# A change to a kernel

A Trainium2 kernel in Tile for eight cores. Each change is traced through the code before it is run; then its result is given, and at the end why.

## The inputs

From the reference program:

~~~python
kernel_name = 'mk_decoder_postln_d1_seqx_r4_c6a8c0'
~~~

The reference program's inputs, by name, type and shape, before any split over the cores:

~~~text
x: bfloat16 [16, 128, 256]
ctx_1024: bfloat16 [16, 128, 256]
L0_attn_w_q: bfloat16 [256, 1024]
L0_attn_w_k: bfloat16 [256, 1024]
L0_attn_w_v: bfloat16 [256, 1024]
L0_attn_w_o: bfloat16 [1024, 256]
L0_xattn_Wq: bfloat16 [256, 1024]
L0_xattn_Wk: bfloat16 [256, 1024]
L0_xattn_Wv: bfloat16 [256, 1024]
L0_xattn_Wo: bfloat16 [1024, 256]
L0_ffn_router_kernel_DE: bfloat16 [256, 8]
L0_ffn_kernel_gating_EDF: bfloat16 [8, 256, 512]
L0_ffn_kernel_up_EDF: bfloat16 [8, 256, 512]
L0_ffn_kernel_down_EFD: bfloat16 [8, 512, 256]
~~~

## The kernel

This version passes the check below. Lines that stand in the diff are not repeated here, as marked.

~~~python
import ml_dtypes
import numpy as np
from concourse import mybir
from concourse.libnrt import get_dma_mask_from_physical, logical_to_physical_core_id, PhysicalAddress
BF = mybir.dt.bfloat16
HF = mybir.dt.float16
F32 = mybir.dt.float32
ALU = mybir.AluOpType
# ... lines 9 to 14 stand in the diff
    pos = np.arange(128)
    cls = (pos // 64) * 4 + pos % 4
    ok = (cls[:, None] // 4 == cls[None] // 4) | (cls[:, None] % 4 == cls[None] % 4)
    onehot = (np.arange(8)[:, None] == cls[None]).astype(np.float32)
    dis = np.zeros((8, 128), np.float32)
    for c in range(8):
        rep = np.where(cls == c)[0][0]
        dis[c] = np.where(ok[rep], 0.0, -BIG)
    ident = np.eye(128, dtype=np.float32)
    nm = np.zeros((128, 128), np.float32)
    ma = np.zeros((128, 128), np.float32)
    sel = np.zeros((128, 8, 128), np.float32)
    for base in (0, 64):
        nm[:, base + 16 : base + 24] = dis.T
        ma[base + 16 : base + 24] = dis
        for p in range(8):
            sel[base + p, p] = -1.0
            sel[base + 16 : base + 24, p] = onehot
    head = np.concatenate([ident, nm, ma], axis=1)
    return head.astype(ml_dtypes.bfloat16), sel.reshape(128, 1024).astype(ml_dtypes.bfloat16)
def kernel(tc, ins, outs):
    nc = tc.nc
    out = outs[0]
    head_np, sel_np = _consts()
    head_d = nc.inline_tensor(head_np, name="c_head")
    sel_d = nc.inline_tensor(sel_np, name="c_sel")
# ... lines 41 to 51 stand in the diff
        sel = pool.tile([128, 8, 128], BF, name="sel")
        wq = pool.tile([128, 2, 1024], BF, name="wq")
        wk = pool.tile([128, 2, 1024], BF, name="wk")
        wv = pool.tile([128, 2, 1024], BF, name="wv")
        wo = pool.tile([128, 8, 256], BF, name="wo")
        xwq = pool.tile([128, 2, 1024], BF, name="xwq")
        xwk = pool.tile([128, 2, 1024], BF, name="xwk")
        xwv = pool.tile([128, 2, 1024], BF, name="xwv")
        xwo = pool.tile([128, 8, 256], BF, name="xwo")
        wr = pool.tile([128, 2, 8], BF, name="wr")
        wg = [pool.tile([128, 2, 512], BF, name=f"wg{e}") for e in range(8)]
        wu = [pool.tile([128, 2, 512], BF, name=f"wu{e}") for e in range(8)]
        wd = [pool.tile([128, 4, 256], BF, name=f"wd{e}") for e in range(8)]
        def kview(name, h=None):
            a = ins[name]
            a = a[:, :] if h is None else a[:, h * 512 : (h + 1) * 512]
            return a.rearrange("(k p) n -> p k n", p=128)
        nc.sync.dma_start(out=x_sb[:], in_=ins["x"][:, :, :].rearrange("b t d -> t b d"))
        nc.scalar.dma_start(out=head[:], in_=head_d[:])
        for h in range(2):
            s = slice(h * 512, (h + 1) * 512)
            nc.sync.dma_start(out=wq[:, :, s], in_=kview("L0_attn_w_q", h))
            nc.sync.dma_start(out=wk[:, :, s], in_=kview("L0_attn_w_k", h))
            if h == 0:
                nc.sync.dma_start(out=sel[:], in_=sel_d[:].rearrange("p (a b) -> p a b", a=8))
            nc.sync.dma_start(out=wv[:, :, s], in_=kview("L0_attn_w_v", h))
        nc.sync.dma_start(out=c_sb[:], in_=ins["ctx_1024"][:, :, :].rearrange("b t d -> t b d"))
        nc.sync.dma_start(out=wo[:], in_=ins["L0_attn_w_o"][:, :].rearrange("(c p) n -> p c n", p=128))
        nc.sync.dma_start(out=xwk[:], in_=kview("L0_xattn_Wk"))
        nc.sync.dma_start(out=xwq[:], in_=kview("L0_xattn_Wq"))
        nc.sync.dma_start(out=xwv[:], in_=kview("L0_xattn_Wv"))
        nc.sync.dma_start(out=xwo[:], in_=ins["L0_xattn_Wo"][:, :].rearrange("(c p) n -> p c n", p=128))
        nc.sync.dma_start(out=wr[:], in_=ins["L0_ffn_router_kernel_DE"][:, :].rearrange("(k p) n -> p k n", p=128))
        for e in range(8):
            nc.sync.dma_start(out=wg[e][:], in_=ins["L0_ffn_kernel_gating_EDF"][e, :, :].rearrange("(k p) n -> p k n", p=128))
            nc.sync.dma_start(out=wu[e][:], in_=ins["L0_ffn_kernel_up_EDF"][e, :, :].rearrange("(k p) n -> p k n", p=128))
            nc.sync.dma_start(out=wd[e][:], in_=ins["L0_ffn_kernel_down_EFD"][e, :, :].rearrange("(c p) n -> p c n", p=128))
        identb = head[:, 0:128]
        nm0 = head[:, 128:256]
        ma = head[:, 256:384]
        identh = pool.tile([128, 128], HF, name="identh")
        nc.vector.tensor_copy(identh[:], identb)
        half = pool.tile([128, 1], F32, name="half")
        nc.gpsimd.memset(half[:], -0.5)
        nms = {}
        for a in range(2):
            for b in range(2):
                for g in range(2):
                    t = pool.tile([128, 128], BF, name=f"nm{a}{b}{g}")
                    nms[a, b, g] = t
                    if a == 0:
                        nc.gpsimd.tensor_copy(t[:], nm0)
                    else:
                        nc.gpsimd.memset(t[:], 0.0)
        every = pool.tile([128, 2, 7, 256], BF, name="every")
# ... lines 107 to 117 stand in the diff
        for a in range(2):
            nc.gpsimd.memset(va[a][:, :, :, 64:65], 1.0)
        srcT = [pool.tile([128, 2, 256], BF, name=f"srcT{a}") for a in range(2)]
        o_sb = {}
        oT = {}
        for a in range(2):
# ... lines 124 to 130 stand in the diff
        x2h = [pool.tile([128, 256], HF, name=f"x2h{b}") for b in range(2)]
        x2l = [pool.tile([128, 256], HF, name=f"x2l{b}") for b in range(2)]
        x2T = [pool.tile([128, 2, 2, 128], HF, name=f"x2T{b}") for b in range(2)]
# ... lines 134 to 401 stand in the diff
                rank = arm.logical % 8
                root = logical_to_physical_core_id(arm.logical - rank, arm.node_id_4)
                if rank:
                    pa = PhysicalAddress.from_phys(root, node_id=arm.node_id_4)
                    for b in range(2):
                        cc.remote_dma(
                            every[:, b, rank - 1, :], mine[b][:], remote_sem=cc.sems[b],
                            pid=pa.pnc, routing_id=pa.rid,
                            dma_engine_mask=get_dma_mask_from_physical(me, root),
                        )
                else:
                    cc.wait_entry_barrier(synchronizes=[every[:]])
                    total = 0
                    for r in range(1, 8):
                        p = logical_to_physical_core_id(arm.logical + r, arm.node_id_4)
                        total += bin(get_dma_mask_from_physical(p, int(arm) % 128)).count("1")
                    for b in range(2):
                        cc.wait_inc(cc.sems[b], total, acquire=[every[:, b]])
        for b in range(2):
            nc.sync.dma_start(out=out[b, :, :], in_=mine[b][:])
        for b in range(2):
            nc.sync.dma_start(
                out=out[:, :, :].rearrange("(r b) t d -> b t r d", b=2)[b, :, 1:8, :], in_=every[:, b],
            )
~~~

## The check

Each version is built for the chip and then run in the instruction-level simulator with its race detector on. The run must end, and the outputs must be finite and agree with the reference within bounds. A version can fail by a data race, a semaphore race, a deadlock, NaN or inf, wrong values, a read of memory that it has not written, or a refusal by the build. The simulator fills memory that was never written with NaN and refuses most reads of bytes that still belong to an earlier tile. Tile gives a tile its slot at its first write; tiles of one tag take their slots in the order in which the code first writes them, while other ready work may be reordered; a deadlock over slots is found when the kernel is built. The race detector takes semaphore waits and drains, with what follows from them, as order. Queue order serves between TensorE's matmuls and transposes, except in the row-tile case below; on another engine it does not order a compute instruction's write after an earlier compute instruction's read, whatever the distance. It also counts as data races, when nothing orders them, two engines on one PSUM bank and 32-partition quadrant, reads included; two matmuls from different row tiles of one tiling mode into one bank and quadrant; and two Pool instructions in which different Q7 cores both read or both write the same 16 partitions, the cores being counted from each operand's start partition. A wait on an engine's compute instruction covers its earlier compute instructions. Most reads of SBUF or PSUM bytes last written under another tensor's name are refused, padding included.

## Change 1, to the kernel above

~~~diff
--- before.py
+++ after.py
@@ -9,6 +9,41 @@
 ACTF = mybir.ActivationFunctionType
 BIG = 1.0e30
 SHARD = ("core_a", "core_b", "hbm")
+ORDER = """
+tin 0@P0; tinE 0@D; Q 2@P0; Q 0@P1; QE 2@A; K 0 0@P2; QE 0@A; K 0 2@P0; KE 0 0@A; KE 0 2@A; V 0 0 0@P1;
+S 0 1 0@P02; VE 0 0 0@A; Q 6@P3; M 0 1 0 1@D; Q 4@P1; M 0 1 0 0@D; QE 6@A; K 0 6@P2; QE 4@A; T 0 1 0@P0;
+K 0 4@P3; KE 0 6@A; TE 0 1 0@D; V 0 1 1@P0; KE 0 4@A; S 0 0 0@P21; VE 0 1 1@A; S 0 0 1@P34; M 0 0 0 1@D;
+S 0 1 1@P05; M 0 0 1 1@D; V 0 1 0@P1; M 0 1 1 0@D; ST 0 1 0@P46; VE 0 1 0@A; M 0 1 1 1@D; tin 1@P0;
+X 0 1 0 0@A; M 0 0 0 0@D; T 0 1 1@P5; V 0 0 1@P1; X 0 1 0 1@A; TE 0 1 1@D; tinE 1@D; T 0 0 0@P2;
+ST 0 1 1@P54; VE 0 0 1@A; TE 0 0 0@D; M 0 0 1 0@D; ST 0 0 0@P20; X 0 1 1 0@A; T 0 0 1@P3; X 0 1 1 1@A;
+AV 0 1 0@P16; TE 0 0 1@D; K 1 4@P5; X 0 0 0 0@A; N 0 1 0@D; AV 0 1 1@P43; X 0 0 0 1@A; ST 0 0 1@P27;
+KE 1 4@A; N 0 1 1@D; AV 0 0 0@P16; X 0 0 1 1@A; OT 0 1 0@P5; N 0 0 0@D; X 0 0 1 0@A; OT 0 1 1@P3; K 1 6@P7;
+OTE 0 1 1@A; AV 0 0 1@P24; OTE 0 1 0@D; KE 1 6@A; OT 0 0 0@P3; N 0 0 1@D; O 0 1@P5; OTE 0 0 0@A; OT 0 0 1@P2;
+LN 0 1@D; K 1 0@P4; OTE 0 0 1@A; V 1 0 1@P3; KE 1 0@A; PW 0 1@G; O 0 0@P2; VE 1 0 1@A; HI 0 1@D; LO 0 1@A;
+X1T 1@P3; K 1 2@P4; LN 0 0@D; X1E 1@A; LOS 0 1@G; XQ 1 0@P3; KE 1 2@A; PW 0 0@G; XQ 1 4@P5; XQE 1 0@A;
+HI 0 0@D; V 1 1 0@P4; XQE 1 4@A; X1T 0@P3; LO 0 0@A; S 1 1 0@P71; VE 1 1 0@D; S 1 1 1@P56; X1E 0@A;
+LOS 0 0@D; V 1 0 0@P2; M 1 1 1 0@D; XQ 0 0@P3; VE 1 0 0@A; M 1 1 0 1@D; V 1 1 1@P5; XQE 0 0@A; M 1 1 1 1@D;
+XQ 0 4@P1; VE 1 1 1@A; M 1 1 0 0@D; S 1 0 0@P32; XQE 0 4@A; T 1 1 1@P5; M 1 0 0 1@D; T 1 1 0@P7; TE 1 1 1@A;
+S 1 0 1@P16; TE 1 1 0@A; M 1 0 0 0@D; ST 1 1 1@P54; ST 1 1 0@P27; M 1 0 1 1@D; X 1 1 1 0@A; T 1 0 0@P3;
+X 1 1 1 1@A; M 1 0 1 0@D; X 1 1 0 1@A; TE 1 0 0@D; AV 1 1 1@P46; T 1 0 1@P3; X 1 1 0 0@A; ST 1 0 0@P15;
+N 1 1 1@D; TE 1 0 1@A; AV 1 1 0@P27; X 1 0 0 1@A; ST 1 0 1@P30; N 1 1 0@D; X 1 0 0 0@A; OT 1 1 1@P5;
+X 1 0 1 0@A; AV 1 0 0@P14; OTE 1 1 1@D; X 1 0 1 1@A; OT 1 1 0@P2; N 1 0 0@D; OTE 1 1 0@A; AV 1 0 1@P05;
+O 1 1@P2; N 1 0 1@D; OT 1 0 1@P0; LN 1 1@D; OT 1 0 0@P5; OTE 1 0 1@A; OTE 1 0 0@D; PW 1 1@G; O 1 0@P5;
+HI 1 1@D; LO 1 1@A; X2T 1 0@P0; LN 1 0@D; Y 1@P1; LOS 1 1@G; X2E 1 0@A; GG 1 4@P0; PW 1 0@G; GG 1 2@P2;
+SI 1 4@A; HI 1 0@D; X2T 1 1@P4; GG 1 0@P3; SI 1 2@A; X2E 1 1@D; LO 1 0@A; GG 1 5@P0; SI 1 0@A; R 1@P2;
+LOS 1 0@D; GG 1 1@P5; SI 1 5@A; R1 1@D; X2T 0 1@P3; GG 1 3@P4; SI 1 1@A; X2E 0 1@D; R2 1@A; X2T 0 0@P3;
+GG 1 7@P5; SI 1 3@A; X2E 0 0@D; R2b 1@D; GG 0 1@P3; SI 1 7@A; R 0@P4; GG 0 5@P2; SI 0 1@A; R1 0@D; R3 1@A;
+GG 0 7@P5; SI 0 5@A; R3b 1@D; GG 0 6@P4; R2 0@A; SI 0 7@A; R2b 0@D; WR 1 1@P2; SI 0 6@A; WR 1 0@P3;
+GG 0 2@P5; WRE 1 1@D; WRE 1 0@A; GG 0 4@P4; SI 0 2@A; XW 1 2@D; XW 1 3@G; GG 0 0@P2; XW 1 0@D; R3 0@A;
+SI 0 4@A; XW 1 1@D; XW 1 6@G; GU 1 0@P5; XW 1 7@D; SI 0 0@A; XW 1 5@D; GU 1 1@P4; R3b 0@D; GU 1 5@P2;
+XW 1 4@D; MU 1 1@D; WR 0 0@P3; GU 1 4@P0; WRE 0 0@A; MU 1 5@D; GU 1 2@P4; XW 0 1@G; XW 0 0@D; GG 0 3@P2;
+XW 0 3@D; MU 1 2@D; GU 0 0@P3; SI 0 3@A; XW 0 2@D; GU 0 1@P7; MU 0 0@D; GU 0 2@P2; MU 1 4@D; DD 1 2@P;
+MU 1 0@D; DD 1 4@P; MU 0 2@D; DD 1 1@P; MU 0 1@D; GU 1 3@P5; WR 0 1@P2; MU 1 3@D; GU 0 3@P7; WRE 0 1@A;
+GU 1 7@P0; MU 0 3@D; XW 0 7@G; DD 1 3@P; XW 0 4@D; XW 0 6@D; GG 1 6@P7; XW 0 5@D; MU 1 7@D; GU 0 7@P2;
+SI 1 6@A; GU 0 5@P5; MU 0 7@D; GU 1 6@P7; MU 0 5@D; GU 0 4@P2; MU 1 6@D; GU 0 6@P5; MU 0 4@D; DD 1 6@P;
+MU 0 6@D; DD 1 7@P; Y 0@P2; DD 0 7@P; DD 0 2@P; DD 0 3@P; DD 0 6@P; DD 0 5@P; DD 0 1@P; DD 0 4@P; DD 0 0@P;
+DD 1 5@P; FL 0@D; DD 1 0@P; FP 0@G; FL 1@D; FM 0@D; FP 1@G; FM 1@D;
+"""
 def input_shard_spec():
     return {"x": (SHARD, None, None), "ctx_1024": (SHARD, None, None)}
 def _consts():
@@ -41,11 +76,8 @@
     import contextlib
     with contextlib.ExitStack() as st:
         pool = st.enter_context(tc.sbuf_pool(name="main", bufs=1))
-        work = st.enter_context(tc.sbuf_pool(name="work", bufs=3))
-        psF = st.enter_context(tc.psum_pool(name="psF", bufs=7))
-        psY = st.enter_context(tc.psum_pool(name="psY", bufs=1))
-        def bank(shape, dt=F32):
-            return psF.tile(shape, dt, name="bank")
+        ring = st.enter_context(tc.sbuf_pool(name="ring", bufs=1))
+        psF = st.enter_context(tc.psum_pool(name="psF", bufs=1))
         x_sb = pool.tile([128, 2, 256], BF, name="x_sb")
         c_sb = pool.tile([128, 2, 256], BF, name="c_sb")
         head = pool.tile([128, 384], BF, name="head")
@@ -107,11 +139,13 @@
         nc.gpsimd.memset(every[:], 0.0)
         warm = pool.tile([128, 512], BF, name="warm")
         nc.vector.memset(warm[:], 0.0)
-        def evac(dst, src, dve=False):
-            if dve:
+        def evac(eng, dst, src):
+            if eng == "D":
                 nc.vector.tensor_copy(dst, src)
             else:
                 nc.scalar.copy(dst, src)
+        def two(eng):
+            return nc.vector if eng == "D" else nc.gpsimd
         qT = [pool.tile([128, 8, 256], HF, name=f"qT{a}") for a in range(2)]
         kT = [pool.tile([128, 8, 256], HF, name=f"kT{a}") for a in range(2)]
         va = [pool.tile([128, 2, 16, 65], HF, name=f"va{a}") for a in range(2)]
@@ -124,7 +158,6 @@
             for b in range(2):
                 o_sb[a, b] = pool.tile([128, 8, 2, 64], HF, name=f"osb{a}{b}")
                 oT[a, b] = pool.tile([128, 8, 128], HF, name=f"oT{a}{b}")
-        x1f = [pool.tile([128, 256], F32, name=f"x1f{b}") for b in range(2)]
         x1h = [pool.tile([128, 256], HF, name=f"x1h{b}") for b in range(2)]
         x1l = [pool.tile([128, 256], HF, name=f"x1l{b}") for b in range(2)]
         x1T = [pool.tile([128, 2, 128], HF, name=f"x1T{b}") for b in range(2)]
@@ -134,268 +167,307 @@
         w8 = [pool.tile([128, 8], BF, name=f"w8{b}") for b in range(2)]
         wrep = [pool.tile([128, 8, 128], BF, name=f"wrep{b}") for b in range(2)]
         mine = [pool.tile([128, 256], BF, name=f"mine{b}") for b in range(2)]
-        Wq, Wk, Wv, Wo = (wq, xwq), (wk, xwk), (wv, xwv), (wo, xwo)
-        mts, pts, keep = {}, {}, {}
-        def tin(a, src):
-            ps = bank([128, 2, 2, 128], BF)
-            for k in range(2):
-                for b in range(2):
-                    nc.tensor.transpose(ps[:, k, b, :], src[:, b, k * 128 : (k + 1) * 128], identb)
-            nc.vector.tensor_copy(srcT[a][:], ps[:].rearrange("p k b t -> p k (b t)"))
-        def proj(dst, w, a, c, dve=False):
-            ps = bank([128, 2, 256])
-            for j in range(2):
+        Wk, Wv, Wo = (wk, xwk), (wv, xwv), (wo, xwo)
+        hi = (x1h, x2h)
+        lo = (x1l, x2l)
+        srcs = (x_sb, c_sb)
+        ps = {}
+        sb = {}
+        count = {}
+        spare = {}
+        def fresh(shape, dt, kind):
+            n = count[kind] = count.get(kind, -1) + 1
+            return pool.tile(shape, dt, name=f"{kind}{n}")
+        def slot(shape, dt, kind, key):
+            if spare.get(kind):
+                name = spare[kind].pop(0)
+            else:
+                n = count[kind] = count.get(kind, -1) + 1
+                name = f"{kind}{n}"
+            held[key] = (kind, name)
+            sb[key] = pool.tile(shape, dt, name=name)
+            return sb[key]
+        def last(key):
+            kind, name = held.pop(key)
+            spare.setdefault(kind, []).append(name)
+            return sb[key]
+        held = {}
+        class Ops:
+            def tin(self, bk, eng, a):
+                p = ps["tin", a] = bk([128, 2, 2, 128], BF)
+                for k in range(2):
+                    for b in range(2):
+                        nc.tensor.transpose(p[:, k, b, :], srcs[a][:, b, k * 128 : (k + 1) * 128], identb)
+            def tinE(self, bk, eng, a):
+                evac(eng, srcT[a][:], ps["tin", a][:].rearrange("p k b t -> p k (b t)"))
+            def proj(self, bk, w, a, c):
+                p = bk([128, 2, 256])
+                for j in range(2):
+                    for k in range(2):
+                        nc.tensor.matmul(
+                            p[:, j, :], w[:, k, (c + j) * 128 : (c + j + 1) * 128], srcT[a][:, k, :],
+                            start=(k == 0), stop=(k == 1),
+                        )
+                return p
+            def Q(self, bk, eng, c):
+                ps["q", c] = self.proj(bk, wq, 0, c)
+            def QE(self, bk, eng, c):
+                evac(eng, qT[0][:, c : c + 2, :], ps["q", c][:])
+            def K(self, bk, eng, a, c):
+                ps["k", a, c] = self.proj(bk, Wk[a], a, c)
+            def KE(self, bk, eng, a, c):
+                evac(eng, kT[a][:, c : c + 2, :], ps["k", a, c][:])
+            def V(self, bk, eng, a, b, h):
+                p = ps["v", a, b, h] = bk([128, 8, 64])
                 for k in range(2):
                     nc.tensor.matmul(
-                        ps[:, j, :], w[:, k, (c + j) * 128 : (c + j + 1) * 128], srcT[a][:, k, :],
-                        start=(k == 0), stop=(k == 1),
+                        p[:].rearrange("p a b -> p (a b)"), srcT[a][:, k, b * 128 : (b + 1) * 128],
+                        Wv[a][:, k, h * 512 : (h + 1) * 512], start=(k == 0), stop=(k == 1),
                     )
-            evac(dst[:, c : c + 2, :], ps[:], dve)
-        def Q(c, dve=False):
-            proj(qT[0], wq, 0, c, dve)
-        def K(a, c, dve=False):
-            proj(kT[a], Wk[a], a, c, dve)
-        def XQ(b, c, dve=False):
-            ps = bank([128, 4, 128])
-            for j in range(4):
+            def VE(self, bk, eng, a, b, h):
+                evac(eng, va[a][:, b, h * 8 : (h + 1) * 8, 0:64], ps["v", a, b, h][:])
+            def X1T(self, bk, eng, b):
+                p = ps["x1", b] = bk([128, 2, 128], HF)
                 for k in range(2):
-                    nc.tensor.matmul(
-                        ps[:, j, :], xwq[:, k, (c + j) * 128 : (c + j + 1) * 128], x1T[b][:, k, :],
-                        start=(k == 0), stop=(k == 1),
-                    )
-            evac(qT[1][:, c : c + 4, b * 128 : (b + 1) * 128], ps[:], dve)
-        def V(a, b, h, dve=False):
-            ps = bank([128, 8, 64])
-            for k in range(2):
-                nc.tensor.matmul(
-                    ps[:].rearrange("p a b -> p (a b)"), srcT[a][:, k, b * 128 : (b + 1) * 128],
-                    Wv[a][:, k, h * 512 : (h + 1) * 512], start=(k == 0), stop=(k == 1),
-                )
-            evac(va[a][:, b, h * 8 : (h + 1) * 8, 0:64], ps[:], dve)
-        def S(a, b, g):
-            ts = slice(b * 128, (b + 1) * 128)
-            nm = nms[a, b, g]
-            pss = [bank([128, 4, 128]) for _ in range(2)]
-            if a == 0:
-                for par in range(2):
-                    r = slice(par * 64, par * 64 + 64)
-                    nc.tensor.matmul(pss[par][:], ma[r, :], sel[r, 0:4, :], start=True, stop=False)
-            for j in range(4):
-                for par in range(2):
-                    r = slice(par * 64, par * 64 + 64)
-                    nc.tensor.matmul(
-                        pss[par][:, j, :], qT[a][r, g * 4 + j, ts], kT[a][r, g * 4 + j, ts],
-                        start=(a == 1), stop=(a == 1 or j == 3),
-                    )
-            for par in range(2):
-                nc.vector.tensor_reduce(
-                    nm[:, par * 64 + g * 4 : par * 64 + g * 4 + 4], pss[par][:],
-                    axis=mybir.AxisListType.X, op=ALU.max,
-                )
-        def T(a, b, g):
-            pt = bank([128, 128], BF)
-            nc.tensor.transpose(pt[:], nms[a, b, g][:], identb)
-            mt = work.tile([128, 128], BF, name="mt")
-            nc.vector.tensor_copy(mt[:], pt[:])
-            mts[a, b, g] = mt
-        def ST(a, b, g):
-            ts = slice(b * 128, (b + 1) * 128)
-            mt = mts[a, b, g]
-            pss = [bank([128, 4, 128]) for _ in range(2)]
-            for j in range(4):
-                for acc in range(2):
+                    nc.tensor.transpose(p[:, k, :], x1h[b][:, k * 128 : (k + 1) * 128], identh[:])
+            def X1E(self, bk, eng, b):
+                evac(eng, x1T[b][:], ps["x1", b][:])
+            def XQ(self, bk, eng, b, c):
+                p = ps["xq", b, c] = bk([128, 4, 128])
+                for j in range(4):
+                    for k in range(2):
+                        nc.tensor.matmul(
+                            p[:, j, :], xwq[:, k, (c + j) * 128 : (c + j + 1) * 128], x1T[b][:, k, :],
+                            start=(k == 0), stop=(k == 1),
+                        )
+            def XQE(self, bk, eng, b, c):
+                evac(eng, qT[1][:, c : c + 4, b * 128 : (b + 1) * 128], ps["xq", b, c][:])
+            def S(self, bk, eng, a, b, g):
+                ts = slice(b * 128, (b + 1) * 128)
+                p = ps["s", a, b, g] = [bk([128, 4, 128]) for _ in range(2)]
+                if a == 0:
                     for par in range(2):
                         r = slice(par * 64, par * 64 + 64)
-                        if acc == 0:
-                            nc.tensor.matmul(
-                                pss[par][:, j, :], kT[a][r, g * 4 + j, ts], qT[a][r, g * 4 + j, ts],
-                                start=True, stop=False,
-                            )
-                        else:
-                            nc.tensor.matmul(
-                                pss[par][:, j, :], sel[r, g * 4 + j, :], mt[r, :], start=False, stop=True,
-                            )
-            pts[a, b, g] = []
-            for par in range(2):
-                pT = work.tile([128, 4, 128], HF, name=f"pT{par}")
-                nc.scalar.activation(pT[:], pss[par][:], ACTF.Exp, scale=0.125)
-                pts[a, b, g].append(pT)
-        def AV(a, b, g):
-            pT = pts[a, b, g]
-            p1 = bank([128, 65])
-            po = bank([128, 7, 65])
-            rc = work.tile([128, 8, 1], F32, name="rc")
-            ov = o_sb[a, b][:, g * 4 : g * 4 + 4, :, :].rearrange("p j a c -> p (j a) c")
-            for h in (7, 0, 1, 2, 3, 4, 5, 6):
-                dst = po[:, h, :] if h < 7 else p1[:]
-                nc.tensor.matmul(dst, pT[h % 2][:, h // 2, :], va[a][:, b, g * 8 + h, :], start=True, stop=True)
-            nc.vector.reciprocal(rc[:, 7], p1[:, 64:65])
-            nc.vector.tensor_scalar_mul(ov[:, 7], p1[:, 0:64], rc[:, 7])
-            nc.vector.reciprocal(rc[:, 0:7], po[:, :, 64:65])
-            nc.vector.tensor_tensor(
-                ov[:, 0:7], po[:, :, 0:64], rc[:, 0:7].broadcast_to([128, 7, 64]), op=ALU.mult,
-            )
-        def OT(a, b, g, dve=False):
-            ps = bank([128, 4, 128], HF)
-            for j in range(4):
-                nc.tensor.transpose(
-                    ps[:, j, :], o_sb[a, b][:, g * 4 + j, :, :].rearrange("p a c -> p (a c)"), identh[:]
-                )
-            evac(oT[a, b][:, g * 4 : g * 4 + 4, :], ps[:], dve)
-        def stats(xr):
-            bs = work.tile([128, 6], F32, name="bs")
-            nc.vector.bn_stats(bs[:], xr)
-            mv = work.tile([128, 2], F32, name="mv")
-            nc.vector.bn_aggr(mv[:], bs[:])
-            ve = work.tile([128, 1], F32, name="ve")
-            nc.vector.tensor_scalar_add(ve[:], mv[:, 1:2], 1e-5)
-            rs = work.tile([128, 1], F32, name="rs")
-            nc.gpsimd.tensor_tensor(rs[:], ve[:], half[:], op=ALU.pow)
-            return mv, rs
-        def O(a, b):
-            ps = bank([128, 256])
-            if a == 0:
-                nc.tensor.matmul(ps[:], identb, x_sb[:, b, :], start=True, stop=False)
-            else:
-                nc.tensor.matmul(ps[:], identh[:], x1h[b][:], start=True, stop=False)
-                nc.tensor.matmul(ps[:], identh[:], x1l[b][:], start=False, stop=False)
-            for c in range(8):
-                nc.tensor.matmul(ps[:], oT[a, b][:, c, :], Wo[a][:, c, :], start=False, stop=(c == 7))
-            mv, rs = stats(ps[:])
-            hi = (x1h, x2h)[a][b]
-            nc.vector.tensor_scalar(hi[:], ps[:], mv[:, 0:1], rs[:], op0=ALU.subtract, op1=ALU.mult)
-            nb = work.tile([128, 1], F32, name="nb")
-            nc.vector.scalar_tensor_tensor(nb[:], mv[:, 0:1], -1.0, rs[:], op0=ALU.mult, op1=ALU.mult)
-            keep[a, b] = (ps, rs, nb)
-        def LO(a, b):
-            ps, rs, nb = keep[a, b]
-            xf = work.tile([128, 256], F32, name="xf")
-            nc.scalar.activation(xf[:], ps[:], ACTF.Identity, scale=rs[:], bias=nb[:])
-            hi = (x1h, x2h)[a][b]
-            lo = (x1l, x2l)[a][b]
-            eng = nc.gpsimd if a == 0 else nc.vector
-            eng.tensor_tensor(lo[:], xf[:], hi[:], op=ALU.subtract)
-        def X1T(b):
-            ps = bank([128, 2, 128], HF)
-            for k in range(2):
-                nc.tensor.transpose(ps[:, k, :], x1h[b][:, k * 128 : (k + 1) * 128], identh[:])
-            nc.vector.tensor_copy(x1T[b][:], ps[:])
-        def X2T(b, i):
-            ps = bank([128, 2, 128], HF)
-            src = (x2h, x2l)[i][b]
-            for k in range(2):
-                nc.tensor.transpose(ps[:, k, :], src[:, k * 128 : (k + 1) * 128], identh[:])
-            evac(x2T[b][:, i], ps[:], i == 0)
-        def R(b):
-            pl = bank([128, 8])
-            n = 0
-            for i in range(2):
+                        nc.tensor.matmul(p[par][:], ma[r, :], sel[r, 0:4, :], start=True, stop=False)
+                for j in range(4):
+                    for par in range(2):
+                        r = slice(par * 64, par * 64 + 64)
+                        nc.tensor.matmul(
+                            p[par][:, j, :], qT[a][r, g * 4 + j, ts], kT[a][r, g * 4 + j, ts],
+                            start=(a == 1), stop=(a == 1 or j == 3),
+                        )
+            def M(self, bk, eng, a, b, g, par):
+                nc.vector.tensor_reduce(
+                    nms[a, b, g][:, par * 64 + g * 4 : par * 64 + g * 4 + 4], ps["s", a, b, g][par][:],
+                    axis=mybir.AxisListType.X, op=ALU.max,
+                )
+            def T(self, bk, eng, a, b, g):
+                p = ps["t", a, b, g] = bk([128, 128], BF)
+                nc.tensor.transpose(p[:], nms[a, b, g][:], identb)
+            def TE(self, bk, eng, a, b, g):
+                mt = sb["mt", a, b, g] = fresh([128, 128], BF, "mt")
+                evac(eng, mt[:], ps["t", a, b, g][:])
+            def ST(self, bk, eng, a, b, g):
+                ts = slice(b * 128, (b + 1) * 128)
+                mt = sb["mt", a, b, g]
+                p = ps["st", a, b, g] = [bk([128, 4, 128]) for _ in range(2)]
+                for j in range(4):
+                    for acc in range(2):
+                        for par in range(2):
+                            r = slice(par * 64, par * 64 + 64)
+                            if acc == 0:
+                                nc.tensor.matmul(
+                                    p[par][:, j, :], kT[a][r, g * 4 + j, ts], qT[a][r, g * 4 + j, ts],
+                                    start=True, stop=False,
+                                )
+                            else:
+                                nc.tensor.matmul(
+                                    p[par][:, j, :], sel[r, g * 4 + j, :], mt[r, :], start=False, stop=True,
+                                )
+            def X(self, bk, eng, a, b, g, par):
+                pT = slot([128, 4, 128], HF, "pT", ("p", a, b, g, par))
+                nc.scalar.activation(pT[:], ps["st", a, b, g][par][:], ACTF.Exp, scale=0.125)
+            def AV(self, bk, eng, a, b, g):
+                p1 = bk([128, 65])
+                po = bk([128, 7, 65])
+                ps["av", a, b, g] = (p1, po)
+                for h in (7, 0, 1, 2, 3, 4, 5, 6):
+                    nc.tensor.matmul(
+                        po[:, h, :] if h < 7 else p1[:], sb["p", a, b, g, h % 2][:, h // 2, :],
+                        va[a][:, b, g * 8 + h, :], start=True, stop=True,
+                    )
+                for par in range(2):
+                    last(("p", a, b, g, par))
+            def N(self, bk, eng, a, b, g):
+                p1, po = ps["av", a, b, g]
+                rc = fresh([128, 8, 1], F32, "rc")
+                ov = o_sb[a, b][:, g * 4 : g * 4 + 4, :, :].rearrange("p j a c -> p (j a) c")
+                nc.vector.reciprocal(rc[:, 7], p1[:, 64:65])
+                nc.vector.reciprocal(rc[:, 0:7], po[:, :, 64:65])
+                nc.vector.tensor_scalar_mul(ov[:, 7], p1[:, 0:64], rc[:, 7])
+                nc.vector.tensor_tensor(
+                    ov[:, 0:7], po[:, :, 0:64], rc[:, 0:7].broadcast_to([128, 7, 64]), op=ALU.mult,
+                )
+            def OT(self, bk, eng, a, b, g):
+                p = ps["ot", a, b, g] = bk([128, 4, 128], HF)
+                for j in range(4):
+                    nc.tensor.transpose(
+                        p[:, j, :], o_sb[a, b][:, g * 4 + j, :, :].rearrange("p a c -> p (a c)"), identh[:]
+                    )
+            def OTE(self, bk, eng, a, b, g):
+                evac(eng, oT[a, b][:, g * 4 : g * 4 + 4, :], ps["ot", a, b, g][:])
+            def O(self, bk, eng, a, b):
+                p = ps["o", a, b] = bk([128, 256])
+                if a == 0:
+                    nc.tensor.matmul(p[:], identb, x_sb[:, b, :], start=True, stop=False)
+                else:
+                    nc.tensor.matmul(p[:], identh[:], x1h[b][:], start=True, stop=False)
+                    nc.tensor.matmul(p[:], identh[:], x1l[b][:], start=False, stop=False)
+                for c in range(8):
+                    nc.tensor.matmul(p[:], oT[a, b][:, c, :], Wo[a][:, c, :], start=False, stop=(c == 7))
+            def stats(self, key, x):
+                bs = fresh([128, 6], F32, "bs")
+                nc.vector.bn_stats(bs[:], x)
+                mv = sb["mv", key] = fresh([128, 2], F32, "mv")
+                nc.vector.bn_aggr(mv[:], bs[:])
+                ve = sb["ve", key] = fresh([128, 1], F32, "ve")
+                nc.vector.tensor_scalar_add(ve[:], mv[:, 1:2], 1e-5)
+            def rstd(self, key):
+                rs = sb["rs", key] = fresh([128, 1], F32, "rs")
+                nc.gpsimd.tensor_tensor(rs[:], sb["ve", key][:], half[:], op=ALU.pow)
+            def LN(self, bk, eng, a, b):
+                self.stats((a, b), ps["o", a, b][:])
+            def PW(self, bk, eng, a, b):
+                self.rstd((a, b))
+            def HI(self, bk, eng, a, b):
+                mv, rs = sb["mv", (a, b)], sb["rs", (a, b)]
+                nc.vector.tensor_scalar(
+                    hi[a][b][:], ps["o", a, b][:], mv[:, 0:1], rs[:], op0=ALU.subtract, op1=ALU.mult
+                )
+                nb = sb["nb", a, b] = fresh([128, 1], F32, "nb")
+                nc.vector.scalar_tensor_tensor(nb[:], mv[:, 0:1], -1.0, rs[:], op0=ALU.mult, op1=ALU.mult)
+            def LO(self, bk, eng, a, b):
+                xf = sb["xf", a, b] = fresh([128, 256], F32, "xf")
+                nc.scalar.activation(
+                    xf[:], ps["o", a, b][:], ACTF.Identity, scale=sb["rs", (a, b)][:], bias=sb["nb", a, b][:]
+                )
+            def LOS(self, bk, eng, a, b):
+                two(eng).tensor_tensor(lo[a][b][:], sb["xf", a, b][:], hi[a][b][:], op=ALU.subtract)
+            def X2T(self, bk, eng, b, i):
+                p = ps["x2", b, i] = bk([128, 2, 128], HF)
+                src = (x2h, x2l)[i][b]
                 for k in range(2):
-                    nc.tensor.matmul(pl[:], x2T[b][:, i, k, :], wr[:, k, :], start=(n == 0), stop=(n == 3))
-                    n += 1
-            lg = work.tile([128, 8], F32, name="lg")
-            nc.vector.tensor_copy(lg[:], pl[:])
-            m8 = work.tile([128, 8], F32, name="m8")
-            nc.vector.max(m8[:], lg[:])
-            ngm = work.tile([128, 1], F32, name="ngm")
-            nc.vector.tensor_scalar_mul(ngm[:], m8[:, 0:1], -0.5)
-            keep["r", b] = (lg, m8, ngm)
-        def R2(b):
-            lg, m8, ngm = keep["r", b]
-            th = work.tile([128, 8], F32, name="th")
-            nc.scalar.activation(th[:], m8[:], ACTF.Tanh, scale=0.5, bias=ngm[:])
-            om = work.tile([128, 8], F32, name="om")
-            nc.vector.tensor_scalar(om[:], th[:], -1.0, 1.0, op0=ALU.mult, op1=ALU.add)
-            nc.vector.reciprocal(om[:], om[:])
-            pr = work.tile([128, 8], F32, name="pr")
-            se = work.tile([128, 1], F32, name="se")
-            nc.vector.scalar_tensor_tensor(pr[:], th[:], 1.0, om[:], op0=ALU.add, op1=ALU.mult, accum_out=se[:])
-            nc.vector.reciprocal(se[:], se[:])
-            z = work.tile([128, 1], F32, name="z")
-            nc.vector.tensor_scalar(z[:], pr[:, 1:2], -1.0, 1.0, op0=ALU.mult, op1=ALU.add)
-            nc.vector.tensor_tensor(z[:], z[:], se[:], op=ALU.mult)
-            keep["z", b] = z
-        def R3(b):
-            lg, m8, ngm = keep["r", b]
-            tw = work.tile([128, 1], F32, name="tw")
-            nc.scalar.activation(tw[:], keep["z", b][:], ACTF.Tanh, scale=0.5)
-            w2 = work.tile([128, 1], F32, name="w2")
-            nc.vector.tensor_scalar(w2[:], tw[:], -0.5, 0.5, op0=ALU.mult, op1=ALU.add)
-            wa = work.tile([128, 8], F32, name="wa")
-            wb = work.tile([128, 8], F32, name="wb")
-            nc.vector.tensor_scalar(wa[:], lg[:], m8[:, 0:1], tw[:], op0=ALU.is_ge, op1=ALU.mult)
-            nc.vector.tensor_scalar(wb[:], lg[:], m8[:, 1:2], w2[:], op0=ALU.is_ge, op1=ALU.mult)
-            nc.vector.tensor_tensor(w8[b][:], wa[:], wb[:], op=ALU.add)
-        def WR(b):
-            for h in range(2):
-                ps = bank([128, 4, 128])
+                    nc.tensor.transpose(p[:, k, :], src[:, k * 128 : (k + 1) * 128], identh[:])
+            def X2E(self, bk, eng, b, i):
+                evac(eng, x2T[b][:, i], ps["x2", b, i][:])
+            def R(self, bk, eng, b):
+                pl = ps["r", b] = bk([128, 8])
+                n = 0
+                for i in range(2):
+                    for k in range(2):
+                        nc.tensor.matmul(pl[:], x2T[b][:, i, k, :], wr[:, k, :], start=(n == 0), stop=(n == 3))
+                        n += 1
+            def R1(self, bk, eng, b):
+                lg = sb["lg", b] = fresh([128, 8], F32, "lg")
+                nc.vector.tensor_copy(lg[:], ps["r", b][:])
+                m8 = sb["m8", b] = fresh([128, 8], F32, "m8")
+                nc.vector.max(m8[:], lg[:])
+                ngm = sb["ngm", b] = fresh([128, 1], F32, "ngm")
+                nc.vector.tensor_scalar_mul(ngm[:], m8[:, 0:1], -0.5)
+            def R2(self, bk, eng, b):
+                th = sb["th", b] = fresh([128, 8], F32, "th")
+                nc.scalar.activation(th[:], sb["m8", b][:], ACTF.Tanh, scale=0.5, bias=sb["ngm", b][:])
+            def R2b(self, bk, eng, b):
+                th = sb["th", b]
+                om = fresh([128, 8], F32, "om")
+                nc.vector.tensor_scalar(om[:], th[:], -1.0, 1.0, op0=ALU.mult, op1=ALU.add)
+                nc.vector.reciprocal(om[:], om[:])
+                pr = fresh([128, 8], F32, "pr")
+                se = fresh([128, 1], F32, "se")
+                nc.vector.scalar_tensor_tensor(pr[:], th[:], 1.0, om[:], op0=ALU.add, op1=ALU.mult, accum_out=se[:])
+                nc.vector.reciprocal(se[:], se[:])
+                z = sb["z", b] = fresh([128, 1], F32, "z")
+                nc.vector.tensor_scalar(z[:], pr[:, 1:2], -1.0, 1.0, op0=ALU.mult, op1=ALU.add)
+                nc.vector.tensor_tensor(z[:], z[:], se[:], op=ALU.mult)
+            def R3(self, bk, eng, b):
+                tw = sb["tw", b] = fresh([128, 1], F32, "tw")
+                nc.scalar.activation(tw[:], sb["z", b][:], ACTF.Tanh, scale=0.5)
+            def R3b(self, bk, eng, b):
+                lg, m8, tw = sb["lg", b], sb["m8", b], sb["tw", b]
+                w2 = fresh([128, 1], F32, "w2")
+                nc.vector.tensor_scalar(w2[:], tw[:], -0.5, 0.5, op0=ALU.mult, op1=ALU.add)
+                wa = fresh([128, 8], F32, "wa")
+                wb = fresh([128, 8], F32, "wb")
+                nc.vector.tensor_scalar(wa[:], lg[:], m8[:, 0:1], tw[:], op0=ALU.is_ge, op1=ALU.mult)
+                nc.vector.tensor_scalar(wb[:], lg[:], m8[:, 1:2], w2[:], op0=ALU.is_ge, op1=ALU.mult)
+                nc.vector.tensor_tensor(w8[b][:], wa[:], wb[:], op=ALU.add)
+            def WR(self, bk, eng, b, h):
+                p = ps["wr", b, h] = bk([128, 4, 128])
                 for j in range(4):
                     e = h * 4 + j
                     nc.tensor.matmul(
-                        ps[:, j, :], w8[b][:, e : e + 1].broadcast_to([128, 128]), identb, start=True, stop=True,
+                        p[:, j, :], w8[b][:, e : e + 1].broadcast_to([128, 128]), identb, start=True, stop=True,
                     )
-                nc.scalar.copy(wrep[b][:, h * 4 : h * 4 + 4, :], ps[:])
-        hts = {}
-        ys = {}
-        def G(b, e):
-            xw = work.tile([128, 2, 128], HF, name=f"xw{e % 2}")
-            eng = nc.vector if e < 2 else nc.gpsimd
-            for k in range(2):
-                eng.tensor_tensor(xw[:, k, :], x2T[b][:, 0, k, :], wrep[b][:, e, :], op=ALU.mult)
-            pg = bank([128, 4, 128])
-            pu = bank([128, 4, 128])
-            for ps, w in ((pg, wg[e]), (pu, wu[e])):
+            def WRE(self, bk, eng, b, h):
+                evac(eng, wrep[b][:, h * 4 : h * 4 + 4, :], ps["wr", b, h][:])
+            def XW(self, bk, eng, b, e):
+                xw = slot([128, 2, 128], HF, "xw", ("xw", b, e))
+                two(eng).tensor_tensor(
+                    xw[:], x2T[b][:, 0], wrep[b][:, e : e + 1, :].broadcast_to([128, 2, 128]), op=ALU.mult
+                )
+            def up(self, bk, w, x):
+                p = bk([128, 4, 128])
                 for f in range(4):
                     for k in range(2):
                         nc.tensor.matmul(
-                            ps[:, f, :], w[:, k, f * 128 : (f + 1) * 128],
-                            x2T[b][:, 0, k, :] if ps is pg else xw[:, k, :],
-                            start=(k == 0), stop=(k == 1),
+                            p[:, f, :], w[:, k, f * 128 : (f + 1) * 128], x[:, k, :], start=(k == 0), stop=(k == 1),
                         )
-            sg = work.tile([128, 4, 128], BF, name="sg")
-            nc.scalar.activation(sg[:], pg[:], ACTF.Silu)
-            hT = work.tile([128, 4, 128], BF, name="hT")
-            nc.vector.tensor_tensor(hT[:], sg[:], pu[:], op=ALU.mult)
-            hts[b, e] = hT
-        def D(b, e):
-            if e == 0:
-                ys[b] = psY.tile([128, 256], F32, name="y")
-                nc.tensor.matmul(ys[b][:], identh[:], x2h[b][:], start=True, stop=False)
-            for c in range(4):
-                nc.tensor.matmul(
-                    ys[b][:], hts[b, e][:, c, :], wd[e][:, c, :], start=False, stop=(e == 7 and c == 3)
-                )
-        def F(b):
-            mv, rs = stats(ys[b][:])
-            nc.vector.tensor_scalar(mine[b][:], ys[b][:], mv[:, 0:1], rs[:], op0=ALU.subtract, op1=ALU.mult)
-        with tc.manual_schedule(engines={mybir.EngineType.PE, mybir.EngineType.Activation}):
-            wps = bank([128, 512])
-            for _ in range(10):
+                return p
+            def GG(self, bk, eng, b, e):
+                ps["g", b, e] = self.up(bk, wg[e], x2T[b][:, 0])
+            def SI(self, bk, eng, b, e):
+                sg = slot([128, 4, 128], BF, "sg", ("sg", b, e))
+                nc.scalar.activation(sg[:], ps["g", b, e][:], ACTF.Silu)
+            def GU(self, bk, eng, b, e):
+                ps["u", b, e] = self.up(bk, wu[e], last(("xw", b, e)))
+            def MU(self, bk, eng, b, e):
+                hT = slot([128, 4, 128], BF, "hT", ("h", b, e))
+                nc.vector.tensor_tensor(hT[:], last(("sg", b, e))[:], ps["u", b, e][:], op=ALU.mult)
+            def Y(self, bk, eng, b):
+                ps["y", b] = bk([128, 256])
+                sb["n", b] = 0
+                nc.tensor.matmul(ps["y", b][:], identh[:], x2h[b][:], start=True, stop=False)
+            def DD(self, bk, eng, b, e):
+                for c in range(4):
+                    sb["n", b] += 1
+                    nc.tensor.matmul(
+                        ps["y", b][:], sb["h", b, e][:, c, :], wd[e][:, c, :], start=False, stop=(sb["n", b] == 32)
+                    )
+                last(("h", b, e))
+            def FL(self, bk, eng, b):
+                self.stats(("f", b), ps["y", b][:])
+            def FP(self, bk, eng, b):
+                self.rstd(("f", b))
+            def FM(self, bk, eng, b):
+                mv, rs = sb["mv", ("f", b)], sb["rs", ("f", b)]
+                nc.vector.tensor_scalar(
+                    mine[b][:], ps["y", b][:], mv[:, 0:1], rs[:], op0=ALU.subtract, op1=ALU.mult
+                )
+        E = mybir.EngineType
+        with tc.manual_schedule(engines={E.PE, E.Activation, E.DVE, E.Pool}):
+            wps = psF.tile([128, 512], F32, name="bank0")
+            for _ in range(6):
                 nc.tensor.matmul(wps[:], warm[:, 0:128], warm[:], start=True, stop=True)
-            tin(0, x_sb)
-            Q(0); K(0, 0, True); Q(2); K(0, 2, True)
-            S(0, 0, 0); V(0, 0, 0); V(0, 1, 0)
-            Q(4); T(0, 0, 0); K(0, 4)
-            ST(0, 0, 0)
-            Q(6); K(0, 6)
-            S(0, 0, 1); V(0, 0, 1); AV(0, 0, 0); V(0, 1, 1)
-            S(0, 1, 0); T(0, 0, 1); ST(0, 0, 1); OT(0, 0, 0)
-            tin(1, c_sb)
-            T(0, 1, 0); S(0, 1, 1); AV(0, 0, 1); ST(0, 1, 0); K(1, 0); OT(0, 0, 1)
-            T(0, 1, 1); AV(0, 1, 0); O(0, 0); ST(0, 1, 1); K(1, 2); OT(0, 1, 0)
-            K(1, 4); K(1, 6); X1T(0); AV(0, 1, 1); LO(0, 0); V(1, 0, 0); XQ(0, 0); OT(0, 1, 1); XQ(0, 4)
-            S(1, 0, 0); O(0, 1); V(1, 0, 1)
-            S(1, 0, 1); T(1, 0, 0); ST(1, 0, 0); X1T(1); LO(0, 1); V(1, 1, 0)
-            T(1, 0, 1); ST(1, 0, 1); XQ(1, 0); AV(1, 0, 0); XQ(1, 4); S(1, 1, 0); OT(1, 0, 0); AV(1, 0, 1); V(1, 1, 1)
-            T(1, 1, 0); S(1, 1, 1); OT(1, 0, 1); ST(1, 1, 0); O(1, 0)
-            T(1, 1, 1); AV(1, 1, 0); ST(1, 1, 1); X2T(0, 0); LO(1, 0); OT(1, 1, 0); AV(1, 1, 1)
-            X2T(0, 1); R(0); OT(1, 1, 1); R2(0); O(1, 1); R3(0); WR(0)
-            G(0, 0); G(0, 1); X2T(1, 0); LO(1, 1); G(0, 2); D(0, 0); X2T(1, 1); R(1); R2(1); G(0, 3); D(0, 1); R3(1)
-            G(0, 4); D(0, 2); WR(1); G(0, 5); D(0, 3); G(0, 6); D(0, 4); G(0, 7); D(0, 5)
-            G(1, 0); D(0, 6); G(1, 1); D(0, 7); F(0); G(1, 2); D(1, 0)
-            for e in range(3, 8):
-                G(1, e); D(1, e - 2)
-            D(1, 6); D(1, 7); F(1)
+            every_op = Ops()
+            for item in ORDER.replace("\n", " ").split(";"):
+                if not item.strip():
+                    continue
+                call, where = item.strip().split("@")
+                name, *args = call.split()
+                banks = list(where[1:])
+                def bk(shape, dt=F32, banks=banks):
+                    return psF.tile(shape, dt, name=f"bank{banks.pop(0)}")
+                getattr(every_op, name)(bk, where[0], *map(int, args))
         with tc.collective(replica_groups=[list(range(8))], shared_outs=[every[:]], sems=2) as cc:
             for arm in tc.SwitchCoreId([mybir.EngineType.Pool]):
                 me = int(arm) % 128
~~~

### Trace

1. The hunks in order.
 - `ORDER`: a text program of op, arguments, engine letter and bank digits.
 - Pools: `work` (3 bufs) and `psY` go. An empty `ring` pool appears, and `psF` becomes bufs=1 with tags `bank0`..`bank7`.
 - `evac` takes an engine letter; `two` picks vector or gpsimd.
 - `x1f` is dropped.
 - The closures become class `Ops`, with `fresh` (own name per tile) and `slot`/`last` (recycled names pT, xw, sg, hT).
 - `manual_schedule` covers PE, Activation, DVE and Pool; warm matmuls go from 10 to 6; an interpreter runs `ORDER`.

2. Python names. `getattr(every_op, name)(bk, where[0], *map(int, args))`: `DD 1 2@P` gives name DD, eng "P", banks []. Methods close over `ps`, `sb`, `wq`, `hi`, `lo`. `held` is defined before the first call. `Wq` is gone, and Q uses `wq`. `keep`, `mts`, `pts`, `x1f` and `work` have no remaining printed user. Do fresh names collide with fixed ones? w20, m80, th0, xw0 and wa0 against w80, wd0, xwq, va0: all distinct.

3. PSUM space: eight tags, one bank each. The largest tile, [128,4,128] F32, is 2048 bytes, one bank. Eight banks fit.

4. When can a cycle over slots arise? All four engines issue in list order, so if each new bank tile comes after every reader of the old one in the list, every dependency points backward. That needs a walk.
 - Start: tin0 takes 0, tinE frees it; Q2 0, Q0 1, QE2 frees 0, K00 2, QE0 frees 1, K02 0, KE00 and KE02 free 2 and 0, V000 1.
 - S010 takes 0,2; VE000 frees 1; Q6 3; M par 1 frees 2; Q4 1; M par 0 frees 0; QE6 frees 3; K06 2; QE4 frees 1; T010 0; K04 3; KE06 frees 2; TE010 frees 0; V011 0; KE04 frees 3.
 - S000 2,1; VE011 frees 0; S001 3,4; M0001 frees 1; S011 0,5; M0011 frees 4; V010 1; M0110 frees 0; ST010 4,6; VE010 frees 1; M0111 frees 5; tin1 0.
 All free at their take.

5. Attention 0 continued.
 - X0100 frees 4, M0000 2; T011 5; V001 1; X0101 6; TE011 5; tinE1 0; T000 2; ST011 5,4; VE001 1; TE000 2; M0010 3; ST000 2,0; X0110 5; T001 3; X0111 4; AV010 1,6; TE001 3; K14 5; X0000 2; N010 1,6; AV011 4,3; X0001 0; ST001 2,7; KE14 5; N011 4,3; AV000 1,6; X0011 7; OT010 5; N000 1,6; X0010 2; OT011 3; K16 7.
 - OTE011 3; AV001 2,4; OTE010 5; KE16 7; OT000 3; N001 2,4; O01 5; OTE000 3; OT001 2; K10 4; OTE001 2; V101 3; O00 2.
 - Bank 5 stays with O01 through LN, HI and LO01; XQ14 takes it afterwards. Bank 2 stays to LO00; V100 follows.
 No take precedes a reader.

6. Attention 1. S110 takes 7,1 after KE16 and N000; S111 5,6 after XQE14 and N000. V100 2, V111 5 (M1110 done), XQ00 3, XQ04 1 (M1101 done). S100 3,2 after XQE00 and VE100. T111 5, T110 7 (M1100 done), S101 1,6 after XQE04 and M1111. ST111 5,4; ST110 2,7; T100 3; AV111 4,6; T101 3; ST100 1,5; AV110 2,7; ST101 3,0; OT111 5 after X1001; AV100 1,4 after X1000; OT110 2; AV101 0,5; O11 2; OT101 0; OT100 5; O10 5 after OTE100. Free each time.

7. FFN. Y1 holds 1 to FM1; does any later item name bank 1? None does: GG, GU, WR and R use 0, 2, 3, 4, 5, 7. GG12 takes 2 after LO11, GG11 5 after LO10. R1 2, X2T01 3, GG13 4, X2T00 3, GG17 5, GG01 3, R0 4, GG05 2, GG07 5, GG06 4, WR11 2, WR10 3, GG02 5, GG04 4, GG00 2: each follows its SI, R1, X2E or WRE. GU10 5, GU11 4, GU15 2, WR00 3, GU14 0, GU12 4 after MU11, GG03 2 after MU15, GU00 3, GU01 7, GU02 2 after SI03, GU13 5 after MU10, WR01 2 after MU02, GU03 7 after MU01, GU17 0 after MU14, GG16 7, GU07 2, GU05 5, GU16 7 after SI16, GU04 2, GU06 5. Y0 takes 2 after MU04. No cycle over banks.

8. Are inputs written before they are read? S g=0 follows QE 0,2 and KE 0,2; S001 and S011 follow QE 4,6 and KE 4,6. S a=1 follows XQE of its half and KE10..16. AV needs `va` for (b, g): VE precedes each. T follows both M parities, eight T in all. LO reads `nb`, made by HI just before; O1b reads x1l after LOS0b. R b follows both X2E halves. XW1e follows WRE11 and WRE10; XW00..03 follow WRE00, and XW04..07 follow WRE01. The KeyError candidates `sb["ngm"]`, `sb["z"]`, `sb["tw"]` have their makers ahead: R1, R2b, R3.

9. Down accumulation. b=1 DDs: 2,4,1,3,6,7,5,0, eight of four matmuls, so `sb["n", b] == 32` falls on the last, DD 1 0, before FL 1. b=0: 7,2,3,6,5,1,4,0, before FL 0; each has its MU ahead. `start` is only on Y, alone in its bank, so interleaving with other banks clears no bits of it: the Trainium skill's PSUM page limits the zero region to the 2 KiB bank of the output.

10. Recycled names. AV returns pT names after its matmuls, and a later X's new tile waits for that. GU returns the xw name just before tracing its own matmuls; the next `slot` call comes in a later item, so the old tile's last reader is already traced. MU asks for hT before returning sg, a different kind. All point backward.

11. SBUF: fixed tiles about 149 KiB. sg peaks at 14 names before the first MU (14 KiB), hT at most 12 KiB, pT and xw under 12 KiB together, xf 4, mt 2, small ones about 2. Under 196 KiB against about 208.

12. Engine legality. Pool gets PW, LOS and XW only: SBUF operands, all from partition 0, so Q7 cores keep the same partitions. Every PSUM evacuation is on D or A. `MU` has one PSUM input. The XW broadcast of wrep [128,1,128] to [128,2,128] is a zero step in the free dim. The ACT scale and bias in LO, and the bias in R2, are [128,1] SBUF tiles.

13. PSUM collisions. S and ST write parities 0 and 1 (row tiles) into two different tags. A later row tile in a reused bank follows the old tile's reader, hence finished matmuls. M on D of one parity and PE on the other touch different banks. LN, HI and LO share a bank across DVE and ACT, but LO reads `nb` made after HI's read, which orders them. Semaphores are the builder's work.

14. Output path: `mine` is fully written by FM before the unchanged remote DMA reads it. The empty `ring` pool holds nothing and its refusal is not shown by any printed line.

15. Weighing: no fault found. The riskiest access is Y 0 on bank 2 amid late GU reuse, closed by `MU 0 4@D` standing before `Y 0@P2`. The remaining doubt is builder behaviour for four manually ordered engines. The forecast is a pass.

Verdict before the run: it passes the check (chance of passing: 88 in 100).

### Result

The version passed the check.

## Why change 1 passed

A near version deadlocked:

~~~text
concourse.bass_interp.DeadlockException: Deadlock detected!
Tile sg_1077 (needed by I-1078, InstActivation from kernel.py::409) is waiting for a slot of tag 'sg' (without tag= or offset=, a tile's tag is its name) of pool 'work' (bufs=4); all of that tag's slots are held by sg_1009, sg_1026, sg_1040, sg_1057.
Tile bank5_1085 (needed by I-1086, InstMatmult from kernel.py::401) is waiting for a slot of tag 'bank5' (without tag= or offset=, a tile's tag is its name) of pool 'psF' (bufs=1); all of that tag's slots are held by bank5_1048.
If the tiles on a line above must be live at the same time, raise bufs= for their tag or give some of them another tag.
[cut]
~~~

From that version to this one (the hunks that bear on the fault; 8 others are left out):

~~~diff
--- before.py
+++ after.py
@@ -77,5 +77,5 @@
     with contextlib.ExitStack() as st:
         pool = st.enter_context(tc.sbuf_pool(name="main", bufs=1))
-        work = st.enter_context(tc.sbuf_pool(name="work", bufs=4))
+        ring = st.enter_context(tc.sbuf_pool(name="ring", bufs=1))
         psF = st.enter_context(tc.psum_pool(name="psF", bufs=1))
         x_sb = pool.tile([128, 2, 256], BF, name="x_sb")
@@ -174,4 +174,23 @@
         ps = {}
         sb = {}
+        count = {}
+        spare = {}
+        def fresh(shape, dt, kind):
+            n = count[kind] = count.get(kind, -1) + 1
+            return pool.tile(shape, dt, name=f"{kind}{n}")
+        def slot(shape, dt, kind, key):
+            if spare.get(kind):
+                name = spare[kind].pop(0)
+            else:
+                n = count[kind] = count.get(kind, -1) + 1
+                name = f"{kind}{n}"
+            held[key] = (kind, name)
+            sb[key] = pool.tile(shape, dt, name=name)
+            return sb[key]
+        def last(key):
+            kind, name = held.pop(key)
+            spare.setdefault(kind, []).append(name)
+            return sb[key]
+        held = {}
         class Ops:
             def tin(self, bk, eng, a):
@@ -406,11 +427,11 @@
                 ps["g", b, e] = self.up(bk, wg[e], x2T[b][:, 0])
             def SI(self, bk, eng, b, e):
-                sg = sb["sg", b, e] = work.tile([128, 4, 128], BF, name="sg")
+                sg = slot([128, 4, 128], BF, "sg", ("sg", b, e))
                 nc.scalar.activation(sg[:], ps["g", b, e][:], ACTF.Silu)
             def GU(self, bk, eng, b, e):
-                ps["u", b, e] = self.up(bk, wu[e], sb["xw", b, e])
+                ps["u", b, e] = self.up(bk, wu[e], last(("xw", b, e)))
             def MU(self, bk, eng, b, e):
-                hT = sb["h", b, e] = work.tile([128, 4, 128], BF, name="hT")
-                nc.vector.tensor_tensor(hT[:], sb["sg", b, e][:], ps["u", b, e][:], op=ALU.mult)
+                hT = slot([128, 4, 128], BF, "hT", ("h", b, e))
+                nc.vector.tensor_tensor(hT[:], last(("sg", b, e))[:], ps["u", b, e][:], op=ALU.mult)
             def Y(self, bk, eng, b):
                 ps["y", b] = bk([128, 256])
~~~

The version holds because no SBUF slot makes the list-ordered engines wait on something later in `ORDER`.

The tight place is `sg`. Before the first `MU` (`MU 1 1`), Activation issues fourteen `SI` items: 1 4, 1 2, 1 0, 1 5, 1 1, 1 3, 1 7, 0 1, 0 5, 0 7, 0 6, 0 2, 0 4, 0 0. `slot` makes a new name whenever `spare` is empty, so fourteen tiles can live together. `last(("sg", b, e))` returns a name only once its reader is being traced, so a reuse waits on an earlier item.

The near version kept `sg` in `work` with `bufs=4`. By order of creation, the four holders in its message are likely `SI` 1 4, 1 2, 1 0 and 1 5, and `sg_1077` is `SI 1 1`. `MU 1 1` heads the `MU` items on DVE and needs that tile; the four readers that would free slots come after it. Activation therefore stops. `bank5_1048`, likely `GG 1 1`, keeps its bank, so PE stops at `GG 1 7@P5`, the second line of the message.

The deciding rule comes from code and message: under `manual_schedule`, a slot freed by an item standing before the one that takes it closes no cycle, while a slot freed by a later item deadlocks when that item itself waits, directly or through its engine's order, on the taker. The build found the cycle, so nothing of the near version reaches a chip.

The trace in hindsight. The forecast was right. Steps 10 and 11 decided it: recycled names point backward, and "sg peaks at 14 names before the first MU" is correct on recount; `hT` peaks at 11, within its stated 12 KiB, and the fixed tiles do sum to about 149 KiB. The bank walk of steps 4 to 7 also holds. Step 12 is false where it says "Pool gets PW, LOS and XW only": `FP 0@G` and `FP 1@G` run there too, through the same `rstd` as `PW`, so nothing changes. The pass settles the two open doubts, the empty `ring` pool and four manually ordered engines, for this build.

To carry over. When a kernel fixes issue order on several engines, count for each tag the tiles written before the first item that frees one, and check that each freeing item stands earlier in the list than the taker.
